# A change to a kernel

A Trainium2 kernel in Tile for eight cores. Each change is traced through the code before it is run; then its result is given, and at the end why.

## The inputs

From the reference program:

~~~python
kernel_name = 'mk_cond_resid_d1_seqx_r4_d7d879'
_drawn_inputs = setup_float32
def setup_float32(seed: int=0):
    np.random.seed(seed)
    _w = jnp.asarray
    def _rec_inputs():
        import jax
        import jax.numpy as jnp
        _rk = jax.random.key(0)
        x = -0.0005207 + 1.001 * jax.random.normal(jax.random.fold_in(_rk, 1), (16, 256, 256), jnp.float32)
        _lenS = 256 - jax.random.randint(jax.random.fold_in(_rk, 7), (16,), 0, max(1, 256 // 4) + 1, jnp.int32)
        _lenS2 = 256 - jax.random.randint(jax.random.fold_in(_rk, 8), (16,), 0, max(1, 256 // 4) + 1, jnp.int32)
        fside_Bx8_0 = jax.random.uniform(jax.random.fold_in(_rk, 11), (16, 8), jnp.float32, 0.0, 0.556406)
        condB_sharedgateprob = jax.random.uniform(jax.random.fold_in(_rk, 12), (16,), jnp.float32, 0.0, 0.794948)
        return (x, fside_Bx8_0, condB_sharedgateprob)
    x, fside_Bx8_0, condB_sharedgateprob = _rec_inputs()
    def _L0_cond_setup():
        import jax, jax.numpy as jnp
        import numpy as np
        E, B, S, D, F = (8, 2, 256, 256, 1024)
        key = jax.random.key(0)
        ks = jax.random.split(key, 9)
        sc_d = 1.0 / np.sqrt(D)
        sc_f = 1.0 / np.sqrt(F)
        hidden_states = jax.random.normal(ks[0], (B, S, D), dtype=jnp.float32)
        gating_probs = jax.nn.softmax(jax.random.normal(ks[1], (B, E), dtype=jnp.float32), axis=-1)
        shared_gate_prob = jax.nn.sigmoid(jax.random.normal(ks[2], (B, 1), dtype=jnp.float32))
        Wg = jax.random.normal(ks[3], (E, D, F), dtype=jnp.float32) * sc_d
        Wu = jax.random.normal(ks[4], (E, D, F), dtype=jnp.float32) * sc_d
        Wd = jax.random.normal(ks[5], (E, F, D), dtype=jnp.float32) * sc_f
        Sg = jax.random.normal(ks[6], (D, F), dtype=jnp.float32) * sc_d
        Su = jax.random.normal(ks[7], (D, F), dtype=jnp.float32) * sc_d
        Sd = jax.random.normal(ks[8], (F, D), dtype=jnp.float32) * sc_f
        return {'hidden_states': hidden_states, 'gating_probs': gating_probs, 'shared_gate_prob': shared_gate_prob, 'Wg': Wg, 'Wu': Wu, 'Wd': Wd, 'Sg': Sg, 'Su': Su, 'Sd': Sd}
    _L0_cond_all = _L0_cond_setup()
    _L0_cond_in = {k: v for k, v in _L0_cond_all.items() if k in ('Wg', 'Wu', 'Wd', 'Sg', 'Su', 'Sd')}
    del _L0_cond_all
    return {'x': x, 'fside_Bx8_0': fside_Bx8_0, 'condB_sharedgateprob': condB_sharedgateprob, 'L0_cond_Wg': _L0_cond_in['Wg'], 'L0_cond_Wu': _L0_cond_in['Wu'], 'L0_cond_Wd': _L0_cond_in['Wd'], 'L0_cond_Sg': _L0_cond_in['Sg'], 'L0_cond_Su': _L0_cond_in['Su'], 'L0_cond_Sd': _L0_cond_in['Sd']}
def setup_float32(seed=0):
    import zlib
    import numpy as np
    out = dict(_drawn_inputs(seed))
    spreads = {}
    factors = {}
    for name, (base, spread) in spreads.items():
        noise = np.random.default_rng([zlib.crc32(name.encode()), seed]).standard_normal(out[name].shape)
        drawn = base * np.exp(spread * noise) if base else spread * noise
        out[name] = jnp.asarray(drawn.astype(out[name].dtype))
    for name, factor in factors.items():
        out[name] = (out[name] * factor).astype(out[name].dtype)
    return out
def setup_inputs():
    return {k: jnp.asarray(v).astype(jnp.bfloat16) for k, v in setup_float32(0).items()}
~~~

## The kernel

This version passes the check below.

~~~python
from contextlib import ExitStack
from concourse import mybir, masks
from concourse.libnrt import PhysicalAddress, logical_to_physical_core_id
from concourse.kernels.custom_comms.operand import get_peer_info
BF = mybir.dt.bfloat16
F32 = mybir.dt.float32
ACT = mybir.ActivationFunctionType
ALU = mybir.AluOpType
ENG = mybir.EngineType
E, F, D = 9, 1024, 256
GROUPS = [list(range(8))]
QUARTERS = [slice(d, d + 64) for d in (0, 128, 64, 192)]
TAIL = 24
LEAD = 1
def input_shard_spec():
    s = ("core_a", "core_b", "hbm")
    return {"x": (s, None, None), "fside_Bx8_0": (s, None), "condB_sharedgateprob": (s,)}
def gather_to_rank0(tc, cc, pieces, waits):
    for arm in tc.SwitchCoreId([ENG.Pool, ENG.SP]):
        node = arm.pa.node_id
        base = arm.logical - arm.logical % 8
        r = arm.logical - base
        pa0 = PhysicalAddress.from_phys(logical_to_physical_core_id(base, node), node_id=node)
        if r:
            peer = get_peer_info(arm.pa, pa0)
            for sem, _, parts, _ in pieces:
                for src, dst in parts:
                    cc.remote_dma(dst(r), src, remote_sem=sem, local_sem=sem, pid=pa0.pnc,
                                  routing_id=pa0.rid, dma_engine_mask=peer.peer_dma_mask)
            for sem, _, parts, _ in pieces:
                cc.wait_inc(sem, bin(peer.peer_dma_mask).count("1") * len(parts),
                            acquire_for_writing=[src for src, _ in parts], block_collective=True)
        else:
            total = 0
            for k in range(1, 8):
                pk = PhysicalAddress.from_phys(logical_to_physical_core_id(base + k, node), node_id=node)
                total += bin(get_peer_info(pk, pa0).peer_dma_mask).count("1")
            for k, piece in enumerate(pieces):
                piece[3](True)
                if k == 0:
                    cc.wait_entry_barrier(synchronizes=[p[1] for p in pieces])
                for sem, sent in waits:
                    if sent[-1] is piece:
                        cc.wait_inc(sem, total * sum(len(p[2]) for p in sent), acquire=[p[1] for p in sent])
                        for p in sent:
                            p[3](False)
def kernel(tc, ins, outs):
    nc = tc.nc
    out = outs[0].rearrange("b s d -> (b s) d").rearrange("(r q p) d -> p r q d", r=8, p=128)
    xrows = ins["x"].rearrange("b s d -> (b s) d")
    x = ins["x"].rearrange("b s d -> (b s) d").rearrange("(q p) d -> p q d", p=128)
    Wg, Wu, Wd = ins["L0_cond_Wg"], ins["L0_cond_Wu"], ins["L0_cond_Wd"]
    Sg, Su, Sd = ins["L0_cond_Sg"], ins["L0_cond_Su"], ins["L0_cond_Sd"]
    with ExitStack() as ctx:
        const = ctx.enter_context(tc.sbuf_pool(name="const", bufs=1))
        work = ctx.enter_context(tc.sbuf_pool(name="work", bufs=5))
        keep = ctx.enter_context(tc.sbuf_pool(name="keep", bufs=1))
        pg = ctx.enter_context(tc.psum_pool(name="pg", bufs=3))
        pu = ctx.enter_context(tc.psum_pool(name="pu", bufs=3))
        pacc = ctx.enter_context(tc.psum_pool(name="pacc", bufs=2))
        xs = const.tile([128, 4, D], BF, name="xs")
        wg = [const.tile([128, 2, F], BF, name=f"wg{e}") for e in range(E)]
        wu = [const.tile([128, 2, F], BF, name=f"wu{e}") for e in range(E)]
        wd = [const.tile([128, 8, D], BF, name=f"wd{e}") for e in range(E)]
        gsrc = [(Wg[e] if e < 8 else Sg).rearrange("(c p) f -> p c f", p=128) for e in range(E)]
        usrc = [(Wu[e] if e < 8 else Su).rearrange("(c p) f -> p c f", p=128) for e in range(E)]
        dsrc = [(Wd[e] if e < 8 else Sd).rearrange("(c p) f -> p c f", p=128) for e in range(E)]
        gp = const.tile([128, 2, 8], BF, name="gp")
        sg = const.tile([128, 2], BF, name="sg")
        ident = const.tile([128, 128], BF, name="ident")
        warm = const.tile([128, 128], BF, name="warm")
        xq0 = const.tile([128, D], BF, name="xq0")
        xq1 = const.tile([128, 128], BF, name="xq1")
        every = [const.tile([128, 7, 2 - i, D], BF, name=f"every{i}") for i in range(2)]
        every_h = const.tile([64, 7, D], BF, name="every_h")
        every_q = [const.tile([32, 7, D], BF, name=f"every_q{i}") for i in range(2)]
        arrivals = (*every_q[::-1], every_h, *every[::-1])
        def load_gu(e, lo, hi):
            f = slice(lo * 128, hi * 128)
            nc.sync.dma_start(out=wg[e][:, :, f], in_=gsrc[e][:, :, f])
            nc.sync.dma_start(out=wu[e][:, :, f], in_=usrc[e][:, :, f])
        def load_d(e, lo, hi):
            nc.sync.dma_start(out=wd[e][:, lo:hi], in_=dsrc[e][:, lo:hi])
        xT = const.tile([128, 2, 2, 128], BF, name="xT")
        xT2 = const.tile([128, 2, 2, 128], BF, name="xT2")
        with tc.manual_schedule(engines={ENG.SP, ENG.Pool, ENG.Activation}):
            nc.gpsimd.dma_start(out=gp[:].rearrange("p b e -> p (b e)"),
                                in_=ins["fside_Bx8_0"].rearrange("b e -> (b e)").partition_broadcast(128))
            nc.gpsimd.dma_start(out=sg[:], in_=ins["condB_sharedgateprob"][:].partition_broadcast(128))
            masks.make_identity(nc, ident[:])
            nc.sync.dma_start(out=xs[:, 0], in_=x[:, 0])
            load_gu(0, 0, 2)
            nc.sync.dma_start_transpose(out=xT[:, 1], in_=xrows[128:256])
            nc.vector.memset(warm[:], 0.0)
            nc.vector.memset(xq0[96:128], 0.0)
            nc.scalar.activation(out=wg[0][:, 0, 256:257], in_=warm[:, 0:1], func=ACT.Silu)
            nc.scalar.dma_start(out=wg[0][:, :, 256:512], in_=gsrc[0][:, :, 256:512])
            nc.scalar.dma_start(out=wu[0][:, :, 256:512], in_=usrc[0][:, :, 256:512])
            for c in range(4, 8, 2):
                load_gu(0, c, c + 2)
                load_d(0, c - 4, c - 2)
            load_gu(1, 0, 2)
            load_d(0, 4, 6)
            load_gu(1, 2, 4)
            load_d(0, 6, 8)
            load_d(1, 0, 4)
            load_gu(1, 4, 8)
            load_d(1, 4, 8)
            for c in range(0, 8, 4):
                load_gu(2, c, c + 4)
                load_d(2, c, c + 4)
            for e in range(3, E):
                load_gu(e, 0, 8)
                for c in range(0, 8, 4):
                    load_d(e, c, c + 4)
                if e == 3:
                    for q in range(2):
                        nc.sync.dma_start_transpose(out=xT2[:, q], in_=xrows[256 + q * 128:384 + q * 128])
                    for q in range(1, 4):
                        nc.sync.dma_start(out=xs[:, q], in_=x[:, q])
                    nc.sync.dma_start(out=xq0[64:96], in_=xrows[448:480])
                    for dh in range(2):
                        nc.sync.dma_start(out=xq1[64 + dh * 32:96 + dh * 32],
                                          in_=xrows[480:512, dh * 128:(dh + 1) * 128])
        coef = const.tile([128, 2, E], F32, name="coef")
        om = const.tile([128, 2], F32, name="om")
        items = [(p, e, c0) for p in range(2) for e in range(E) for c0 in range(0, 8, 2)]
        a, b = items[:36], items[36:]
        state = {}
        def project(dst, w, it, q=None):
            p, e, c0 = it
            xt = (xT, xT2)[p]
            if it == (0, 0, 0):
                for k in range(2):
                    for j in range(2):
                        nc.tensor.matmul(dst[:, j, q * 128:(q + 1) * 128], w[:, k, j * 128:(j + 1) * 128],
                                         xt[:, q, k], start=j + k + q == 0, stop=k == 1, skip_group_check=True)
                return
            for j in range(2):
                for k in range(2):
                    nc.tensor.matmul(dst[:, j, :], w[:, k, (c0 + j) * 128:(c0 + j + 1) * 128],
                                     xt[:, :, k], start=k == 0, stop=k == 1)
        def gate_up(it):
            p, e, c0 = it
            g = pg.tile([128, 2, 256], F32, name="g")
            u = pu.tile([128, 2, 256], F32, name="u")
            if it == (0, 0, 0):
                for q in range(2):
                    project(g, wg[e], it, q)
                    project(u, wu[e], it, q)
            else:
                project(g, wg[e], it)
            s = work.tile([128, 2, 256], BF, name="s")
            nc.scalar.activation(out=s[:], in_=g[:], func=ACT.Silu)
            if it != (0, 0, 0):
                project(u, wu[e], it)
            if p:
                h = keep.tile([128, 2, 256], BF, name=f"h{e}_{c0}")
            else:
                h = work.tile([128, 2, 256], BF, name="h")
            nc.vector.scalar_tensor_tensor(out=h[:], in0=u[:], scalar=coef[:, p, e:e + 1], in1=s[:],
                                           op0=ALU.mult, op1=ALU.mult)
            state[it] = h
        def down(it, acc, q0, nq):
            p, e, c0 = it
            h = state[it]
            for j in range(2):
                for q in range(nq):
                    t = (q0 + q) % 2 * 128
                    nc.tensor.matmul(acc[:, q, :], h[:, j, t:t + 128], wd[e][:, c0 + j, :],
                                     start=e == 0 and c0 + j + q == 0, stop=e == E - 1 and c0 + j == 7,
                                     skip_group_check=True)
        def down_by_parity(it, acc, t):
            p, e, c0 = it
            h = state[it]
            for j in range(2):
                for o in range(0, 64, 32):
                    nc.tensor.matmul(acc[j * 64 + o:j * 64 + o + 32, :], h[:, j, t + o:t + o + 32], wd[e][:, c0 + j, :],
                                     start=e == 0 and c0 == 0, stop=e == E - 1 and c0 == 6, skip_group_check=True)
        def down_by_fours(pair, acc, t):
            for i, it in enumerate(pair):
                p, e, c0 = it
                h = state[it]
                for j in range(2):
                    o = i * 64 + j * 32
                    nc.tensor.matmul(acc[o:o + 32, :], h[:, j, t:t + 32], wd[e][:, c0 + j, :],
                                     start=e == 0 and c0 < 4, stop=e == E - 1 and c0 >= 4, skip_group_check=True)
        def down_last_quarter(lo, hi, late, t):
            chunks = [(it, j) for it in b for j in range(2)]
            first, rest = chunks[:-TAIL], chunks[-TAIL:]
            n = len(first) // 2 - LEAD
            work = []
            for g in range(4):
                rows = slice(g * 32, (g + 1) * 32)
                dh = slice(g % 2 * 128, (g % 2 + 1) * 128)
                side = first[:n] if g < 2 else first[n:]
                work.append([((lo, hi)[g // 2][rows, :], c, dh, i == 0, i == len(side) - 1) for i, c in enumerate(side)]
                            + [(late[g // 2][rows, :], c, QUARTERS[g], i == 0, i == TAIL - 1)
                               for i, c in enumerate(rest)])
            busy = [0] * 4
            while any(work):
                g = min((g for g in range(4) if work[g]), key=lambda g: (busy[g], g))
                dst, ((p, e, c0), j), d, start, stop = work[g].pop(0)
                nc.tensor.matmul(dst, state[p, e, c0][:, j, t:t + 32], wd[e][:, c0 + j, d], start=start, stop=stop,
                                 skip_group_check=True)
                busy[g] += d.stop - d.start
        y = const.tile([128, 3, D], BF, name="y")
        def finish(cc, acc, q0, nq):
            nc.vector.tensor_add(out=y[:, q0:q0 + nq], in0=acc[:], in1=xs[:, q0:q0 + nq])
            ev, ys = every[q0 // 2], y[:, q0:q0 + nq]
            def store(own):
                if own:
                    nc.sync.dma_start(out=out[:, 0, q0:q0 + nq], in_=ys)
                else:
                    for q in range(nq):
                        nc.sync.dma_start(out=out[:, 1:8, q0 + q], in_=ev[:, :, q])
            return cc.sems[0], ev[:].rearrange("p r q d -> p r (q d)"), [
                (ys.rearrange("p q d -> p (q d)"), lambda r: ev[:, r - 1].rearrange("p q d -> p (q d)"))], store
        def finish_first_half(cc, acc):
            part = const.tile([64, D], F32, name="part")
            yh = const.tile([64, D], BF, name="yh0")
            ev, rows = every_h, out[0:64, :, 3]
            nc.vector.tensor_add(out=part[:], in0=acc[64:128], in1=xs[0:64, 3])
            nc.vector.tensor_add(out=yh[:], in0=acc[0:64], in1=part[:])
            def store(own):
                if own:
                    nc.gpsimd.dma_start(out=rows[:, 0], in_=yh[:])
                else:
                    nc.sync.dma_start(out=rows[:, 1:8], in_=ev[:])
            return cc.sems[1], ev[:], [(yh[:], lambda r: ev[:, r - 1])], store
        def finish_third_quarter(cc, acc):
            part = const.tile([64, D], F32, name="part_q0")
            sums = [const.tile([32, D], F32, name=f"sum_q0{i}") for i in range(2)]
            yq = const.tile([32, D], BF, name="yq0")
            ev, rows = every_q[0], out[64:96, :, 3]
            nc.vector.tensor_add(out=part[:], in0=acc[64:128], in1=xq0[64:128])
            for i in range(2):
                o = slice(i * 32, (i + 1) * 32)
                nc.vector.tensor_add(out=sums[i][:], in0=acc[o], in1=part[o])
            nc.vector.tensor_add(out=yq[:], in0=sums[0][:], in1=sums[1][:])
            def store(own):
                if own:
                    nc.gpsimd.dma_start(out=rows[:, 0], in_=yq[:])
                else:
                    nc.sync.dma_start(out=rows[:, 1:8], in_=ev[:])
            return cc.sems[2], ev[:], [(yq[:], lambda r: ev[:, r - 1])], store
        def fold_last_quarter(lo, hi):
            part = const.tile([64, 128], F32, name="part_q1")
            early = const.tile([128, 64], F32, name="early_q1")
            for c in range(0, 128, 64):
                nc.vector.tensor_add(out=part[:, c:c + 64], in0=hi[64:128, c:c + 64], in1=xq1[64:128, c:c + 64])
            for i in range(2):
                d = slice(i * 64, (i + 1) * 64)
                nc.vector.tensor_add(out=early[d], in0=lo[0:64, d], in1=part[:, d])
            return early
        def finish_last_quarter(cc, late, early):
            yq = const.tile([128, 64], BF, name="yq1")
            ev, rows = every_q[1], out[96:128, :, 3]
            for i in range(2):
                rs = slice(i * 64, (i + 1) * 64)
                nc.vector.tensor_add(out=yq[rs], in0=late[i][rs], in1=early[rs])
            parts = [(yq[k * 32:(k + 1) * 32], d) for k, d in enumerate(QUARTERS)]
            own = const.tile([32, D], BF, name="own_q1")
            for src, d in parts:
                nc.vector.tensor_copy(out=own[:, d], in_=src)
            def store(mine):
                if mine:
                    nc.gpsimd.dma_start(out=rows[:, 0], in_=own[:])
                else:
                    nc.sync.dma_start(out=rows[:, 1:8], in_=ev[:])
            return cc.sems[3], ev[:], [(src, lambda r, d=d: ev[:, r - 1, d]) for src, d in parts], store
        with tc.manual_schedule(engines={ENG.PE, ENG.DVE, ENG.Activation}):
            dummy = pu.tile([128, 512], F32, name="dummy", tag="u")
            def warmup(n):
                for _ in range(n):
                    nc.tensor.matmul(dummy[:, 0:128], warm[:], warm[:], start=True, stop=True)
            warmup(17)
            for c in range(2):
                pt = pg.tile([128, 128], BF, name=f"pt{c}", tag="g")
                nc.tensor.transpose(pt[:], xs[:, 0, c * 128:(c + 1) * 128], ident[:])
                nc.vector.tensor_copy(out=xT[:, 0, c], in_=pt[:])
            warmup(3)
            nc.vector.tensor_scalar(out=om[:], in0=sg[:], scalar1=-1.0, scalar2=1.0, op0=ALU.mult, op1=ALU.add)
            for blk in range(2):
                nc.vector.tensor_scalar(out=coef[:, blk, 0:8], in0=gp[:, blk, :], scalar1=om[:, blk:blk + 1],
                                        scalar2=None, op0=ALU.mult)
            nc.vector.tensor_copy(out=coef[:, :, 8], in_=sg[:])
            acc0 = pacc.tile([128, 2, D], F32, name="acc0", tag="acc")
            acc1 = pacc.tile([128, 1, D], F32, name="acc1", tag="acc")
            late = b[-7:]
            for i, it in enumerate(items):
                gate_up(it)
                if it == (0, 7, 0):
                    for t in arrivals:
                        head = t[0:1].rearrange("p r q d -> p (r q d)") if len(t.shape) == 4 else \
                            t[0:1].rearrange("p r d -> p (r d)")
                        nc.gpsimd.tensor_copy(out=head[:, 0:1], in_=state[it][0:1, 0, 0:1])
                    cc = ctx.enter_context(tc.collective(replica_groups=GROUPS, sems=4,
                                                         shared_outs=[t[:] for t in arrivals]))
                if i > 1 and items[i - 2] not in late:
                    prev = items[i - 2]
                    if prev[0]:
                        down(prev, acc1, 2, 1)
                    else:
                        down(prev, acc0, 0, 2)
                    if prev == a[-1]:
                        first = finish(cc, acc0, 0, 2)
                        gather_to_rank0(tc, cc, [first], [])
            for it in late:
                down(it, acc1, 2, 1)
            second = finish(cc, acc1, 2, 1)
            gather_to_rank0(tc, cc, [second], [(cc.sems[0], [first, second])])
            nc.tensor.addr_align(256, offset=204)
            acc = pacc.tile([128, D], F32, name="acc_h0", tag="acc")
            for it in b:
                down_by_parity(it, acc, 128)
            piece = finish_first_half(cc, acc)
            gather_to_rank0(tc, cc, [piece], [(piece[0], [piece])])
            acc = pacc.tile([128, D], F32, name="acc_q0", tag="acc")
            for i in range(0, 36, 2):
                down_by_fours(b[i:i + 2], acc, 192)
            third = finish_third_quarter(cc, acc)
            lo, hi = [pg.tile([128, 128], F32, name=f"acc_q1{n}", tag="g") for n in ("lo", "hi")]
            late = [pu.tile([128, 64], F32, name=f"acc_q1{n}", tag="u") for n in range(2)]
            down_last_quarter(lo, hi, late, 224)
            early = fold_last_quarter(lo, hi)
            last = finish_last_quarter(cc, late, early)
            nc.sync.clobber_nop(outs=[nc.sync.lower_ap(every[0][:])])
            gather_to_rank0(tc, cc, [third, last], [(p[0], [p]) for p in (third, last)])
~~~

## The check

Each version is built for the chip and then run in the instruction-level simulator with its race detector on. The run must end, and the outputs must be finite and agree with the reference within bounds. A version can fail by a data race, a semaphore race, a deadlock, NaN or inf, wrong values, a read of memory that it has not written, or a refusal by the build. The simulator fills memory that was never written with NaN and refuses most reads of bytes that still belong to an earlier tile. Tile gives a tile its slot at its first write; tiles of one tag take their slots in the order in which the code first writes them, while other ready work may be reordered; a deadlock over slots is found when the kernel is built.

## Change 1, to the kernel above

~~~diff
--- before.py
+++ after.py
@@ -10,6 +10,8 @@
 E, F, D = 9, 1024, 256
 GROUPS = [list(range(8))]
 QUARTERS = [slice(d, d + 64) for d in (0, 128, 64, 192)]
+LAG = (5, 6)
+TOKENS = (256, 192, 64)
 TAIL = 24
 LEAD = 1
 def input_shard_spec():
@@ -46,7 +48,7 @@
                             p[3](False)
 def kernel(tc, ins, outs):
     nc = tc.nc
-    out = outs[0].rearrange("b s d -> (b s) d").rearrange("(r q p) d -> p r q d", r=8, p=128)
+    out = outs[0].rearrange("b s d -> (b s) d").rearrange("(r n) d -> n r d", r=8)
     xrows = ins["x"].rearrange("b s d -> (b s) d")
     x = ins["x"].rearrange("b s d -> (b s) d").rearrange("(q p) d -> p q d", p=128)
     Wg, Wu, Wd = ins["L0_cond_Wg"], ins["L0_cond_Wu"], ins["L0_cond_Wd"]
@@ -54,11 +56,12 @@
     with ExitStack() as ctx:
         const = ctx.enter_context(tc.sbuf_pool(name="const", bufs=1))
         work = ctx.enter_context(tc.sbuf_pool(name="work", bufs=5))
+        pairs = ctx.enter_context(tc.sbuf_pool(name="pairs", bufs=3))
         keep = ctx.enter_context(tc.sbuf_pool(name="keep", bufs=1))
         pg = ctx.enter_context(tc.psum_pool(name="pg", bufs=3))
         pu = ctx.enter_context(tc.psum_pool(name="pu", bufs=3))
         pacc = ctx.enter_context(tc.psum_pool(name="pacc", bufs=2))
-        xs = const.tile([128, 4, D], BF, name="xs")
+        xs = const.tile([128, 2, D], BF, name="xs")
         wg = [const.tile([128, 2, F], BF, name=f"wg{e}") for e in range(E)]
         wu = [const.tile([128, 2, F], BF, name=f"wu{e}") for e in range(E)]
         wd = [const.tile([128, 8, D], BF, name=f"wd{e}") for e in range(E)]
@@ -71,10 +74,9 @@
         warm = const.tile([128, 128], BF, name="warm")
         xq0 = const.tile([128, D], BF, name="xq0")
         xq1 = const.tile([128, 128], BF, name="xq1")
-        every = [const.tile([128, 7, 2 - i, D], BF, name=f"every{i}") for i in range(2)]
-        every_h = const.tile([64, 7, D], BF, name="every_h")
+        every = [const.tile([TOKENS[p] // 2, 7, 2, D], BF, name=f"every{p}") for p in range(2)]
         every_q = [const.tile([32, 7, D], BF, name=f"every_q{i}") for i in range(2)]
-        arrivals = (*every_q[::-1], every_h, *every[::-1])
+        arrivals = (*every_q[::-1], *every[::-1])
         def load_gu(e, lo, hi):
             f = slice(lo * 128, hi * 128)
             nc.sync.dma_start(out=wg[e][:, :, f], in_=gsrc[e][:, :, f])
@@ -82,7 +84,7 @@
         def load_d(e, lo, hi):
             nc.sync.dma_start(out=wd[e][:, lo:hi], in_=dsrc[e][:, lo:hi])
         xT = const.tile([128, 2, 2, 128], BF, name="xT")
-        xT2 = const.tile([128, 2, 2, 128], BF, name="xT2")
+        xT2 = const.tile([128, 2, 256], BF, name="xT2")
         with tc.manual_schedule(engines={ENG.SP, ENG.Pool, ENG.Activation}):
             nc.gpsimd.dma_start(out=gp[:].rearrange("p b e -> p (b e)"),
                                 in_=ins["fside_Bx8_0"].rearrange("b e -> (b e)").partition_broadcast(128))
@@ -96,27 +98,28 @@
             nc.scalar.activation(out=wg[0][:, 0, 256:257], in_=warm[:, 0:1], func=ACT.Silu)
             nc.scalar.dma_start(out=wg[0][:, :, 256:512], in_=gsrc[0][:, :, 256:512])
             nc.scalar.dma_start(out=wu[0][:, :, 256:512], in_=usrc[0][:, :, 256:512])
-            for c in range(4, 8, 2):
-                load_gu(0, c, c + 2)
-                load_d(0, c - 4, c - 2)
+            load_gu(0, 4, 6)
+            load_gu(0, 6, 8)
             load_gu(1, 0, 2)
-            load_d(0, 4, 6)
+            load_d(0, 0, 4)
             load_gu(1, 2, 4)
-            load_d(0, 6, 8)
-            load_d(1, 0, 4)
-            load_gu(1, 4, 8)
-            load_d(1, 4, 8)
-            for c in range(0, 8, 4):
-                load_gu(2, c, c + 4)
-                load_d(2, c, c + 4)
-            for e in range(3, E):
-                load_gu(e, 0, 8)
+            load_gu(1, 4, 6)
+            load_d(0, 4, 8)
+            load_gu(1, 6, 8)
+            for e in range(2, 4):
                 for c in range(0, 8, 4):
-                    load_d(e, c, c + 4)
-                if e == 3:
+                    load_gu(e, c, c + 4)
+                    load_d(e - 1, c, c + 4)
+            for e in range(4, E + 1):
+                if e < E:
+                    load_gu(e, 0, 8)
+                for c in range(0, 8, 4 if e < 8 else 8):
+                    load_d(e - 1, c, c + (4 if e < 8 else 8))
+                if e == 6:
                     for q in range(2):
-                        nc.sync.dma_start_transpose(out=xT2[:, q], in_=xrows[256 + q * 128:384 + q * 128])
-                    for q in range(1, 4):
+                        nc.sync.dma_start_transpose(out=xT2[:, :, q * 128:q * 128 + 128],
+                                                    in_=xrows[256 + q * 128:384 + q * 128])
+                    for q in range(1, 2):
                         nc.sync.dma_start(out=xs[:, q], in_=x[:, q])
                     nc.sync.dma_start(out=xq0[64:96], in_=xrows[448:480])
                     for dh in range(2):
@@ -124,59 +127,116 @@
                                           in_=xrows[480:512, dh * 128:(dh + 1) * 128])
         coef = const.tile([128, 2, E], F32, name="coef")
         om = const.tile([128, 2], F32, name="om")
+        hsum, wsum, hpair = {}, {}, {}
+        h2 = keep.tile([128, 8 * E, TOKENS[2]], BF, name="h2")
+        sm = const.tile([128, 7, 128], F32, name="sm")
+        r = [const.tile([128, 128], F32, name=f"r{i}") for i in range(4)]
+        def sum_weights(w, v):
+            nc.vector.tensor_add(out=w[:, :, 0:2], in0=v[:, :, :, 0:128], in1=v[:, :, :, 128:256])
+            nc.vector.tensor_sub(out=w[:, :, 2:4].rearrange("p i a d -> p i (a d)"), in0=v[:, :, 0], in1=v[:, :, 1])
+            nc.vector.tensor_add(out=w[:, :, 4], in0=v[:, :, 0, 0:128], in1=v[:, :, 1, 128:256])
+        def sum_weights_half(n):
+            w = pairs.tile([128, 2, 5, 128], BF, name="wsum", bufs=5)
+            e, c = divmod(n % 18 * 4, 8)
+            sum_weights(w, wd[e][:, c:c + 4].rearrange("p (i j) d -> p i j d", j=2))
+            wsum[n] = w
+        def sum_hidden_half(n):
+            t = pairs.tile([128, 2, 5, 128], BF, name="hsum", bufs=5)
+            h, m = hpair[n], TOKENS[n // 18] // 2
+            nc.vector.tensor_add(out=t[:, :, 0:2, 0:m], in0=h[:, :, 0].rearrange("p i (a d) -> p i a d", a=2),
+                                 in1=h[:, :, 1].rearrange("p i (a d) -> p i a d", a=2))
+            nc.vector.tensor_sub(out=t[:, :, 2:4, 0:m], in0=h[:, :, :, m:2 * m], in1=h[:, :, :, 0:m])
+            nc.vector.tensor_add(out=t[:, :, 4, 0:m], in0=h[:, :, 0, 0:m], in1=h[:, :, 1, m:2 * m])
+            hsum[n] = t
+        def down_products(p, k):
+            n, i = divmod(p * 36 + k, 2)
+            e, c = divmod(k * 2, 8)
+            m = TOKENS[p] // 2
+            h, t, w = hpair[n][:, i], hsum[n][:, i, :, 0:m], wsum[n][:, i]
+            ha, hb = h[:, 0, 0:m], h[:, 1, m:2 * m]
+            ba, bb = wd[e][:, c, 0:128], wd[e][:, c + 1, 128:256]
+            if k == 0:
+                m_acc[p] = [pacc.tile([128, 4, 128], F32, name=f"m{p}{i}", tag="acc") for i in range(2)]
+            for m1, (a, b) in enumerate(((t[:, 4], w[:, 4]), (hb, w[:, 2]), (t[:, 0], bb), (t[:, 3], w[:, 1]),
+                                         (t[:, 1], ba), (ha, w[:, 3]), (t[:, 2], w[:, 0]))):
+                dst = m_acc[p][m1 // 4][:, m1 % 4]
+                if p:
+                    dst, a, b = dst[:, 0:m], b, a
+                nc.tensor.matmul(dst, a, b, start=k == 0 and m1 % 4 == 0, stop=k == 35, skip_group_check=True)
+        m_acc = {}
+        def take_products(p):
+            m = 128 if p == 0 else TOKENS[p] // 2
+            for i in range(2):
+                n = 4 - i
+                nc.scalar.copy(out=sm[:, 4 * i:4 * i + n, 0:m], in_=m_acc[p][i][:, 0:n, 0:m])
+        def combine_products(p, xb, yb):
+            m = 128 if p == 0 else TOKENS[p] // 2
+            m1, n4, m5, n7, m2, m3, m6 = [sm[:, i, 0:m] for i in range(7)]
+            c11, c12, c21, c22 = [t[:, 0:m] for t in r]
+            add, sub = nc.vector.tensor_add, nc.vector.tensor_sub
+            yield lambda: sub(out=c11, in0=m1, in1=n4)
+            yield lambda: sub(out=c21, in0=m2, in1=n4)
+            yield lambda: add(out=c12, in0=m3, in1=m5)
+            yield lambda: sub(out=c22, in0=m1, in1=m2)
+            yield lambda: sub(out=c11, in0=c11, in1=m5)
+            yield lambda: add(out=c22, in0=c22, in1=m3)
+            yield lambda: add(out=yb(1, 0), in0=c21, in1=xb(1, 0))
+            yield lambda: add(out=yb(0, 1), in0=c12, in1=xb(0, 1))
+            yield lambda: sub(out=c11, in0=c11, in1=n7)
+            yield lambda: add(out=c22, in0=c22, in1=m6)
+            yield lambda: add(out=yb(0, 0), in0=c11, in1=xb(0, 0))
+            yield lambda: add(out=yb(1, 1), in0=c22, in1=xb(1, 1))
         items = [(p, e, c0) for p in range(2) for e in range(E) for c0 in range(0, 8, 2)]
-        a, b = items[:36], items[36:]
+        items += [(2, e, c0) for e in range(E) for c0 in range(0, 8, 4)]
+        b = [(2, e, c0) for e in range(E) for c0 in range(0, 8, 2)]
         state = {}
         def project(dst, w, it, q=None):
             p, e, c0 = it
-            xt = (xT, xT2)[p]
+            xt = (lambda k: xT[:, :, k], lambda k: xT2[:, k, 0:192], lambda k: xT2[:, k, 192:256])[p]
             if it == (0, 0, 0):
                 for k in range(2):
                     for j in range(2):
                         nc.tensor.matmul(dst[:, j, q * 128:(q + 1) * 128], w[:, k, j * 128:(j + 1) * 128],
-                                         xt[:, q, k], start=j + k + q == 0, stop=k == 1, skip_group_check=True)
+                                         xT[:, q, k], start=j + k + q == 0, stop=k == 1, skip_group_check=True)
                 return
-            for j in range(2):
+            for j in range(dst.shape[1]):
                 for k in range(2):
                     nc.tensor.matmul(dst[:, j, :], w[:, k, (c0 + j) * 128:(c0 + j + 1) * 128],
-                                     xt[:, :, k], start=k == 0, stop=k == 1)
+                                     xt(k), start=k == 0, stop=k == 1)
         def gate_up(it):
             p, e, c0 = it
-            g = pg.tile([128, 2, 256], F32, name="g")
-            u = pu.tile([128, 2, 256], F32, name="u")
+            n = TOKENS[p]
+            g = pg.tile([128, 2, 256], F32, name="g")[:].rearrange("p j t -> p (j t)")
+            u = pu.tile([128, 2, 256], F32, name="u")[:].rearrange("p j t -> p (j t)")
+            s = work.tile([128, 2, 256], BF, name="s")[:].rearrange("p j t -> p (j t)")
+            v = work.tile([128, 2, 256], BF, name="v")[:].rearrange("p j t -> p (j t)")
+            g, u, s, v = [t[:, 0:(4 if p == 2 else 2) * n].rearrange("p (j t) -> p j t", t=n) for t in (g, u, s, v)]
             if it == (0, 0, 0):
                 for q in range(2):
                     project(g, wg[e], it, q)
                     project(u, wu[e], it, q)
             else:
                 project(g, wg[e], it)
-            s = work.tile([128, 2, 256], BF, name="s")
-            nc.scalar.activation(out=s[:], in_=g[:], func=ACT.Silu)
+            nc.scalar.activation(out=s, in_=g, func=ACT.Silu)
             if it != (0, 0, 0):
                 project(u, wu[e], it)
-            if p:
-                h = keep.tile([128, 2, 256], BF, name=f"h{e}_{c0}")
+            if p == 2:
+                h = h2[:, e * 8 + c0:e * 8 + c0 + 4]
+                nc.vector.scalar_tensor_tensor(out=h, in0=u, scalar=coef[:, 1, e:e + 1], in1=s,
+                                               op0=ALU.mult, op1=ALU.mult)
+                for c in range(0, 4, 2):
+                    state[p, e, c0 + c] = h[:, c:c + 2]
             else:
-                h = work.tile([128, 2, 256], BF, name="h")
-            nc.vector.scalar_tensor_tensor(out=h[:], in0=u[:], scalar=coef[:, p, e:e + 1], in1=s[:],
-                                           op0=ALU.mult, op1=ALU.mult)
-            state[it] = h
-        def down(it, acc, q0, nq):
-            p, e, c0 = it
-            h = state[it]
-            for j in range(2):
-                for q in range(nq):
-                    t = (q0 + q) % 2 * 128
-                    nc.tensor.matmul(acc[:, q, :], h[:, j, t:t + 128], wd[e][:, c0 + j, :],
-                                     start=e == 0 and c0 + j + q == 0, stop=e == E - 1 and c0 + j == 7,
-                                     skip_group_check=True)
-        def down_by_parity(it, acc, t):
-            p, e, c0 = it
-            h = state[it]
-            for j in range(2):
-                for o in range(0, 64, 32):
-                    nc.tensor.matmul(acc[j * 64 + o:j * 64 + o + 32, :], h[:, j, t + o:t + o + 32], wd[e][:, c0 + j, :],
-                                     start=e == 0 and c0 == 0, stop=e == E - 1 and c0 == 6, skip_group_check=True)
+                k, i = divmod(p * 36 + c0 // 2 + e * 4, 2)
+                if i == 0:
+                    hpair[k] = pairs.tile([128, 2, 2, 256], BF, name="hpair", bufs=5)[:, :, :, 0:n]
+                h = hpair[k][:, i]
+                nc.scalar.activation(out=v, in_=u, func=ACT.Copy, scale=coef[:, p, e:e + 1])
+                nc.vector.tensor_mul(out=h, in0=s, in1=v)
+                if i:
+                    sum_hidden_half(k)
+                    sum_weights_half(k)
+                state[it] = h
         def down_by_fours(pair, acc, t):
             for i, it in enumerate(pair):
                 p, e, c0 = it
@@ -204,35 +264,25 @@
                 nc.tensor.matmul(dst, state[p, e, c0][:, j, t:t + 32], wd[e][:, c0 + j, d], start=start, stop=stop,
                                  skip_group_check=True)
                 busy[g] += d.stop - d.start
-        y = const.tile([128, 3, D], BF, name="y")
-        def finish(cc, acc, q0, nq):
-            nc.vector.tensor_add(out=y[:, q0:q0 + nq], in0=acc[:], in1=xs[:, q0:q0 + nq])
-            ev, ys = every[q0 // 2], y[:, q0:q0 + nq]
+        y = const.tile([128, 2, D], BF, name="y")
+        yT = const.tile([128, 2, TOKENS[1]], BF, name="yT")
+        y1 = const.tile([TOKENS[1] // 2, 2, D], BF, name="y1")
+        def finish(cc, p, ys):
+            ev, h, t0 = every[p], TOKENS[p] // 2, p * 256
             def store(own):
-                if own:
-                    nc.sync.dma_start(out=out[:, 0, q0:q0 + nq], in_=ys)
-                else:
-                    for q in range(nq):
-                        nc.sync.dma_start(out=out[:, 1:8, q0 + q], in_=ev[:, :, q])
+                for q in range(2):
+                    rows = out[t0 + q * h:t0 + (q + 1) * h]
+                    if own:
+                        nc.sync.dma_start(out=rows[:, 0], in_=ys[:, q])
+                    else:
+                        nc.sync.dma_start(out=rows[:, 1:8], in_=ev[:, :, q])
             return cc.sems[0], ev[:].rearrange("p r q d -> p r (q d)"), [
                 (ys.rearrange("p q d -> p (q d)"), lambda r: ev[:, r - 1].rearrange("p q d -> p (q d)"))], store
-        def finish_first_half(cc, acc):
-            part = const.tile([64, D], F32, name="part")
-            yh = const.tile([64, D], BF, name="yh0")
-            ev, rows = every_h, out[0:64, :, 3]
-            nc.vector.tensor_add(out=part[:], in0=acc[64:128], in1=xs[0:64, 3])
-            nc.vector.tensor_add(out=yh[:], in0=acc[0:64], in1=part[:])
-            def store(own):
-                if own:
-                    nc.gpsimd.dma_start(out=rows[:, 0], in_=yh[:])
-                else:
-                    nc.sync.dma_start(out=rows[:, 1:8], in_=ev[:])
-            return cc.sems[1], ev[:], [(yh[:], lambda r: ev[:, r - 1])], store
         def finish_third_quarter(cc, acc):
             part = const.tile([64, D], F32, name="part_q0")
             sums = [const.tile([32, D], F32, name=f"sum_q0{i}") for i in range(2)]
             yq = const.tile([32, D], BF, name="yq0")
-            ev, rows = every_q[0], out[64:96, :, 3]
+            ev, rows = every_q[0], out[448:480]
             nc.vector.tensor_add(out=part[:], in0=acc[64:128], in1=xq0[64:128])
             for i in range(2):
                 o = slice(i * 32, (i + 1) * 32)
@@ -243,7 +293,7 @@
                     nc.gpsimd.dma_start(out=rows[:, 0], in_=yq[:])
                 else:
                     nc.sync.dma_start(out=rows[:, 1:8], in_=ev[:])
-            return cc.sems[2], ev[:], [(yq[:], lambda r: ev[:, r - 1])], store
+            return cc.sems[1], ev[:], [(yq[:], lambda r: ev[:, r - 1])], store
         def fold_last_quarter(lo, hi):
             part = const.tile([64, 128], F32, name="part_q1")
             early = const.tile([128, 64], F32, name="early_q1")
@@ -255,7 +305,7 @@
             return early
         def finish_last_quarter(cc, late, early):
             yq = const.tile([128, 64], BF, name="yq1")
-            ev, rows = every_q[1], out[96:128, :, 3]
+            ev, rows = every_q[1], out[480:512]
             for i in range(2):
                 rs = slice(i * 64, (i + 1) * 64)
                 nc.vector.tensor_add(out=yq[rs], in0=late[i][rs], in1=early[rs])
@@ -268,7 +318,7 @@
                     nc.gpsimd.dma_start(out=rows[:, 0], in_=own[:])
                 else:
                     nc.sync.dma_start(out=rows[:, 1:8], in_=ev[:])
-            return cc.sems[3], ev[:], [(src, lambda r, d=d: ev[:, r - 1, d]) for src, d in parts], store
+            return cc.sems[2], ev[:], [(src, lambda r, d=d: ev[:, r - 1, d]) for src, d in parts], store
         with tc.manual_schedule(engines={ENG.PE, ENG.DVE, ENG.Activation}):
             dummy = pu.tile([128, 512], F32, name="dummy", tag="u")
             def warmup(n):
@@ -285,44 +335,50 @@
                 nc.vector.tensor_scalar(out=coef[:, blk, 0:8], in0=gp[:, blk, :], scalar1=om[:, blk:blk + 1],
                                         scalar2=None, op0=ALU.mult)
             nc.vector.tensor_copy(out=coef[:, :, 8], in_=sg[:])
-            acc0 = pacc.tile([128, 2, D], F32, name="acc0", tag="acc")
-            acc1 = pacc.tile([128, 1, D], F32, name="acc1", tag="acc")
-            late = b[-7:]
+            combine = [combine_products(0, lambda t, d: xs[:, t, d * 128:(d + 1) * 128],
+                                        lambda t, d: y[:, t, d * 128:(d + 1) * 128]),
+                       combine_products(1, lambda t, d: xT2[:, d, t * 96:(t + 1) * 96],
+                                        lambda t, d: yT[:, d, t * 96:(t + 1) * 96])]
             for i, it in enumerate(items):
                 gate_up(it)
                 if it == (0, 7, 0):
                     for t in arrivals:
                         head = t[0:1].rearrange("p r q d -> p (r q d)") if len(t.shape) == 4 else \
                             t[0:1].rearrange("p r d -> p (r d)")
-                        nc.gpsimd.tensor_copy(out=head[:, 0:1], in_=state[it][0:1, 0, 0:1])
-                    cc = ctx.enter_context(tc.collective(replica_groups=GROUPS, sems=4,
+                        nc.gpsimd.tensor_copy(out=head[:, 0:1], in_=state[0, 7, 0][0:1, 0, 0:1])
+                    cc = ctx.enter_context(tc.collective(replica_groups=GROUPS, sems=3,
                                                          shared_outs=[t[:] for t in arrivals]))
-                if i > 1 and items[i - 2] not in late:
-                    prev = items[i - 2]
-                    if prev[0]:
-                        down(prev, acc1, 2, 1)
-                    else:
-                        down(prev, acc0, 0, 2)
-                    if prev == a[-1]:
-                        first = finish(cc, acc0, 0, 2)
-                        gather_to_rank0(tc, cc, [first], [])
-            for it in late:
-                down(it, acc1, 2, 1)
-            second = finish(cc, acc1, 2, 1)
-            gather_to_rank0(tc, cc, [second], [(cc.sems[0], [first, second])])
-            nc.tensor.addr_align(256, offset=204)
-            acc = pacc.tile([128, D], F32, name="acc_h0", tag="acc")
-            for it in b:
-                down_by_parity(it, acc, 128)
-            piece = finish_first_half(cc, acc)
-            gather_to_rank0(tc, cc, [piece], [(piece[0], [piece])])
+                for p in range(2):
+                    k = i - LAG[p] - 36 * p
+                    if 0 <= k < 36:
+                        down_products(p, k)
+                    if k == 35:
+                        take_products(p)
+                    if k > 35:
+                        for _ in range(3):
+                            for step in combine[p]:
+                                step()
+                                break
+                if i == 46:
+                    first = finish(cc, 0, y[:])
+                    gather_to_rank0(tc, cc, [first], [])
+                if i == 60:
+                    nc.tensor.addr_align(256, offset=33)
+                if i == 87:
+                    pt = pg.tile([TOKENS[1] // 2, 2, D], BF, name="y1t", tag="g")
+                    for t in range(2):
+                        for d in range(2):
+                            nc.tensor.transpose(pt[:, t, d * 128:(d + 1) * 128], yT[:, d, t * 96:(t + 1) * 96], ident[:])
+                    nc.scalar.copy(out=y1[:], in_=pt[:])
+                    second = finish(cc, 1, y1[:])
+                    gather_to_rank0(tc, cc, [second], [(cc.sems[0], [first, second])])
             acc = pacc.tile([128, D], F32, name="acc_q0", tag="acc")
             for i in range(0, 36, 2):
-                down_by_fours(b[i:i + 2], acc, 192)
+                down_by_fours(b[i:i + 2], acc, 0)
             third = finish_third_quarter(cc, acc)
             lo, hi = [pg.tile([128, 128], F32, name=f"acc_q1{n}", tag="g") for n in ("lo", "hi")]
             late = [pu.tile([128, 64], F32, name=f"acc_q1{n}", tag="u") for n in range(2)]
-            down_last_quarter(lo, hi, late, 224)
+            down_last_quarter(lo, hi, late, 32)
             early = fold_last_quarter(lo, hi)
             last = finish_last_quarter(cc, late, early)
             nc.sync.clobber_nop(outs=[nc.sync.lower_ap(every[0][:])])
~~~

### Trace

1. Hunks in order.
 - `LAG`, `TOKENS` are added, and `out` is re-viewed as `n r d`.
 - A pool `pairs` appears, `xs` shrinks to two blocks, `every` becomes two tiles of 128 and 96 partitions, and `every_h` goes.
 - `xT2` becomes [128, 2, 256], and the weight loads are reordered.
 - Seven-product helpers are added, using `hpair`, `hsum`, `wsum`, `sm`, `r` and `m_acc` (tag `acc`).
 - `items` becomes 36 + 36 + 18 = 90, and `gate_up` gains `v`.
 - `finish` is rewritten, semaphores drop from 4 to 3, and the main loop gains lags, transposes and a moved `addr_align`.

2. Is every weight byte still loaded?
 - Expert 0 gate/up: 0–2 on SP, 2–4 on ACT, 4–6 and 6–8 on SP. Expert 1: 0–2, 2–4, 4–6, 6–8. Experts 2 and 3 go in halves, 4 to 8 whole.
 - Down: `load_d(0, 0, 4)` and `load_d(0, 4, 8)`. The loops load e-1 = 1, 2, then 3 to 6 in halves. At e = 8 and e = 9 the step is 8, giving experts 7 and 8 whole. Nothing is missed.
 - At `e == 6`, `xT2`, `xs[:, 1]`, `xq0` and `xq1` are loaded. Both `xT2` transposes stay on SP, the stream of the earlier transpose, so the Trainium skill's two-stream corruption warning does not arise.

3. Is the algebra right? Let A be token half by j, and B be j by column half.
 - `sum_hidden_half`: t0 = A11+A12, t1 = A21+A22, t2 = A21-A11, t3 = A22-A12, t4 = A11+A22.
 - `sum_weights`: w0 = B11+B12, w1 = B21+B22, w2 = B11-B21, w3 = B12-B22, w4 = B11+B22.
 - Products in order: M1; A22(B11-B21) = -M4; t0·B22 = M5; t3·w1 = -M7; t1·B11 = M2; A11·w3 = M3; t2·w0 = M6.
 - `sm` is unpacked as `m1, n4, m5, n7, m2, m3, m6`, matching tile 0 indices 0–3 and tile 1 indices 0–2.
 - C11 = m1-n4-m5-n7, C21 = m2-n4, C12 = m3+m5, C22 = m1-m2+m3+m6. All four agree with Strassen's signs.

4. Do indices meet between producer and consumer?
 - For k = 0, n = 0, i = 0, e = 0, c = 0. For k = 3, n = 1, i = 1, c = 6, while `sum_weights_half(1)` takes chunks 4–7, whose second pair is 6, 7. For p = 1, k = 35: n = 35, i = 1, and n % 18 = 17 gives e = 8, c = 4, second pair 6, 7. Good.
 - `m` is 128 or 96. `hsum` is read only at `0:m`, which is what was written.

5. PSUM bits. `m_acc` tiles are [128, 4, 128] F32, exactly one 2 KiB bank.
 - `start=k == 0 and m1 % 4 == 0` clears the bank once on its first matmul. The other columns find clear bits and overwrite, then accumulate: the skill's idiom for groups sharing a bank with disjoint columns.
 - For p = 1 the operands swap, so the output is 128 columns-of-D by 96 tokens. `take_products` reads only `0:m`, and only three slots of tile 1, so no unwritten word is read.
 - Banks: 3 + 3 + 2 = 8.

6. Slots: can a rotation deadlock?
 - `hpair[n+5]` is first written at item 2n+10. The last reader of `hpair[n]` comes at 2n+6 (lag 5) or 2n+7 (lag 6), before it in PE order. `hsum` and `wsum` follow one item later.
 - `hpair[14]` is also read by the Pool copies at item 28. Its slot is reused at item 38, and those copies precede the collective in the code.
 - Tag `acc`: products 0 end at item 40 with `take_products(0)`, and products 1 begin at item 42. Products 1 end at 77, `acc_q0` follows. ACT waits only on earlier PE work. No cycle.

7. Does `break` inside `for step in combine[p]` end the generator? It remains referenced by the list, so it resumes. Three steps at each of items 41 to 44 make twelve, and `finish(cc, 0, y[:])` is at 46. The second runs at 78 to 81, and the transposes are at 87. `sm` and `r` are rewritten from 77 onward, after the first combine.

8. Operands.
 - The widest DVE pattern, `w[:, :, 0:2]`, has three free dimensions, which fits the skill's three 3-D patterns for tensor_tensor. All the new sums start at partition 0, so no two-quadrant input pair arises among them.
 - `activation(... ACT.Copy, scale=coef[...])` has a [128, 1] SBUF scale and PSUM input, which ACT may read.
 - The `y1t` transposes give [96, 128] bf16 outputs in even contiguous runs; all 96 × 2 × 256 elements are written before `nc.scalar.copy`.

9. The p = 2 path.
 - `project` loops `dst.shape[1]` = 4 chunks of 64. `h2` takes four chunks, and `state[2, e, c0 + c]` is set for c = 0, 2, so all 36 keys of `b` exist. Offsets t = 0 and 32 are tokens 448 and 480, matching `xq0`, `xq1`, and `out[448:480]`, `out[480:512]`.
 - `v` is created but never written for p = 2. As a slot comes at first write, it should take none. How the builder treats a wholly unused tile is not shown.

10. Output and semaphores.
 - `finish` rows: 0–127, 128–255, then 256–351, 352–447. With the quarters, 512 rows are covered once.
 - `xb` for p = 1 uses `xT2[:, d, t * 96:...]`, the transposed residual.
 - Semaphore 0 carries first and second, waited as total × 2; semaphores 1 and 2 carry third and last. `every_h` and its wait leave together.

11. Space.
 - Weights 110592, arrivals 21504, `pairs` 10240 + 12800 + 12800 = 35840, `work` 10240, `h2` 9216, `sm` and `r` 5632, the rest about 12.4 thousand. Near 205400 bytes against about 212,800, more than 5 KiB spare.

12. Precision. Operand sums are rounded to bf16 and products kept in fp32. The expert term is of order 0.4 beside a residual of order 1, so a few bf16 roundings add error of a few thousandths. The exact bound is not shown.

13. Weighing. No certain fault was met. The riskiest access is the reuse of the `acc` banks by the second product set, closed by `take_products(p)` at k = 35, before item 42. Remaining doubt is the unused `v` and the numeric bound. The forecast is that it should pass.

Verdict before the run: it passes the check (chance of passing: 84 in 100).

### Result

The version passed the check.

## Why change 1 passed

A near version read memory that it had not written, or went out of bounds:

~~~text
concourse.bass_interp.WorkerFailure: Worker process crashed during simulation: 1 (exit code 1), 2 (exit code 1), 3 (exit code 1), 4 (exit code 1), 5 (exit code 1), 6 (exit code 1), 7 (exit code 1), 8 (exit code 1)
Worker 1 raised RuntimeError: Attempt to read data for psum tensor m10_1381 (id: 92) accessed memory that's potentially conflicting with
- m00_394 (line 159, id: 16)
(The other workers' errors are in this exception's `raised`, and on stderr.)
~~~

From that version to this one:

~~~diff
--- before.py
+++ after.py
@@ -166,7 +166,8 @@
         m_acc = {}
         def take_products(p):
+            m = 128 if p == 0 else TOKENS[p] // 2
             for i in range(2):
                 n = 4 - i
-                nc.scalar.copy(out=sm[:, 4 * i:4 * i + n], in_=m_acc[p][i][:, 0:n])
+                nc.scalar.copy(out=sm[:, 4 * i:4 * i + n, 0:m], in_=m_acc[p][i][:, 0:n, 0:m])
         def combine_products(p, xb, yb):
             m = 128 if p == 0 else TOKENS[p] // 2
~~~

The easiest place to break is the second product set, which is narrower than the first. `TOKENS[1]` is 192, so `m` is 96, and `down_products` writes `dst[:, 0:m]`: 96 of the 128 fp32 words in each of the four column groups of `m10`, and in the first three of `m11`. Both sets share tag `acc` in `pacc`, whose `bufs=2` gives each p=1 tile a slot that a p=0 tile used with all 128 words per group.

What keeps it right is in `take_products`: `m = 128 if p == 0 else TOKENS[p] // 2`, then `in_=m_acc[p][i][:, 0:n, 0:m]`. The read covers exactly what the matmuls wrote, and `combine_products` takes `sm[:, i, 0:m]`.

The near version copied `m_acc[p][i][:, 0:n]`. For p=1 that includes words 96 to 127 of each group, which `m10` never wrote. The message names that pair: a read of psum tensor `m10` in memory conflicting with `m00`. The rule comes from the check and the message: most reads of bytes still belonging to an earlier tile are refused, and this copy's read was. The near version's extra words went to columns of `sm` that the second combine does not read.

Order also holds: `take_products(0)` is at item 40, and the second set starts at item 42.

On a chip. No chip run of this version is shown, and a pass in the simulator leaves that open.

The trace in hindsight. The forecast was right. Step 5 decided it: `take_products` "reads only `0:m`" is exactly the line that separates this version from the near one. Step 13 ranked the `acc` reuse riskiest but cited the item order rather than the read width.

Step 6 is false in "ACT waits only on earlier PE work": `scale=coef[:, p, e:e + 1]` waits on DVE's writes of `coef`, and reuse of `s` and `v` waits on DVE's `tensor_mul`. Those are earlier too, so its conclusion stands.

Step 12's size of the expert term is a guess. The result settles its bound and step 9's unused `v` for the check.

To carry over. When a PSUM tag's slots are reused by a tile of the same shape that is filled more narrowly, compare the columns each matmul writes with the columns the evacuating copy reads, once for every width.
